# A change to a kernel

A Trainium2 kernel in Tile for eight cores. Each change is traced through the code before it is run; then its result is given, and at the end why.

## The reference

~~~python
import numpy as np
import jax
import jax.numpy as jnp
def _softmax(x, axis=-1):
    return jax.nn.softmax(x, axis=axis)
def _gelu(x):
    return jax.nn.gelu(x, approximate=True)
def _silu(x):
    return jax.nn.silu(x)
def _sigmoid(x):
    return jax.nn.sigmoid(x)
def _layernorm(x, axis=-1, eps=1e-05):
    m = jnp.mean(x, axis=axis, keepdims=True)
    v = jnp.var(x, axis=axis, keepdims=True)
    return (x - m) / jnp.sqrt(v + eps)
def _scatter_add(tgt, idx, src, axis=0):
    return tgt.at[idx].add(src)
def _segment_sum(src, seg, n):
    return jax.ops.segment_sum(src, seg, n)
kernel_name = 'mk_flamingo_gated_d1_seqx_r4_4d35fd'
def setup_float32(seed: int=0):
    np.random.seed(seed)
    _w = jnp.asarray
    def _rec_inputs():
        import jax
        import jax.numpy as jnp
        _rk = jax.random.key(0)
        x = 7.22e-05 + 1 * jax.random.normal(jax.random.fold_in(_rk, 1), (16, 128, 512), jnp.float32)
        _lenS = 128 - jax.random.randint(jax.random.fold_in(_rk, 7), (16,), 0, max(1, 128 // 4) + 1, jnp.int32)
        _lenS2 = 128 - jax.random.randint(jax.random.fold_in(_rk, 8), (16,), 0, max(1, 128 // 4) + 1, jnp.int32)
        _ctx_2048P = jax.random.normal(jax.random.fold_in(_rk, 11), (16, 16, 512), jnp.float32)
        _ctx_2048c = jax.random.dirichlet(jax.random.fold_in(_rk, 511), 0.3 * jnp.ones((16,), jnp.float32), (16, 128))
        _ctx_2048t = jnp.einsum('bsk,bkd->bsd', _ctx_2048c, _ctx_2048P)
        _ctx_2048t = _ctx_2048t * jax.lax.rsqrt(jnp.mean(jnp.square(_ctx_2048t)) + 1e-12) * 0.953939
        ctx_2048 = 4.13588e-05 + 0.999923 * (_ctx_2048t + 0.3 * jax.random.normal(jax.random.fold_in(_rk, 611), (16, 128, 512), jnp.float32))
        _g = jax.random.normal(jax.random.fold_in(_rk, 9001), (2, 1), jnp.float32)
        _g = jnp.sign(_g) * jnp.maximum(jnp.abs(_g), 1.0) + (_g == 0) * 1.0
        g_xattn = _g[0]
        g_ffn = _g[1]
        return (x, ctx_2048, g_xattn, g_ffn)
    x, ctx_2048, g_xattn, g_ffn = _rec_inputs()
    def _L0_xattn_setup():
        import jax, jax.numpy as jnp
        import numpy as np
        N_HEAD = 8
        key = jax.random.key(0)
        k1, k2, k3 = jax.random.split(key, 3)
        b, d, m = (4, 256, 512)
        c, n = (256, 512)
        q = jax.random.normal(k1, (b, d, m), dtype=jnp.float32)
        k = jax.random.normal(k2, (d // d * b, d, n), dtype=jnp.float32).reshape(b, d, n)
        v = jax.random.normal(k3, (b, c, n), dtype=jnp.float32)
        return {'q': q, 'k': k, 'v': v}
    _L0_xattn_all = _L0_xattn_setup()
    _L0_xattn_in = {k: v for k, v in _L0_xattn_all.items() if k in ()}
    del _L0_xattn_all
    def _L0_ffn_setup():
        import jax, jax.numpy as jnp
        import numpy as np
        B, S, H = (2, 256, 512)
        E, F = (16, 256)
        TOP_K = 4
        SH_F = 1408
        key = jax.random.key(0)
        ks = jax.random.split(key, 9)
        sc = 0.02
        return {'hidden_states': jax.random.normal(ks[0], (B, S, H), dtype=jnp.float32), 'w_router': jax.random.normal(ks[1], (H, E), dtype=jnp.float32) * sc, 'w_gate': jax.random.normal(ks[2], (E, H, F), dtype=jnp.float32) * sc, 'w_up': jax.random.normal(ks[3], (E, H, F), dtype=jnp.float32) * sc, 'w_down': jax.random.normal(ks[4], (E, F, H), dtype=jnp.float32) * sc, 'w_sh_gate': jax.random.normal(ks[5], (H, SH_F), dtype=jnp.float32) * sc, 'w_sh_up': jax.random.normal(ks[6], (H, SH_F), dtype=jnp.float32) * sc, 'w_sh_down': jax.random.normal(ks[7], (SH_F, H), dtype=jnp.float32) * sc, 'w_sh_expert_gate': jax.random.normal(ks[8], (H, 1), dtype=jnp.float32) * sc}
    _L0_ffn_all = _L0_ffn_setup()
    _L0_ffn_in = {k: v for k, v in _L0_ffn_all.items() if k in ('w_router', 'w_gate', 'w_up', 'w_down', 'w_sh_gate', 'w_sh_up', 'w_sh_down', 'w_sh_expert_gate')}
    del _L0_ffn_all
    return {'x': x, 'ctx_2048': ctx_2048, 'g_xattn': g_xattn, 'g_ffn': g_ffn, 'L0_ffn_w_router': _L0_ffn_in['w_router'], 'L0_ffn_w_gate': _L0_ffn_in['w_gate'], 'L0_ffn_w_up': _L0_ffn_in['w_up'], 'L0_ffn_w_down': _L0_ffn_in['w_down'], 'L0_ffn_w_sh_gate': _L0_ffn_in['w_sh_gate'], 'L0_ffn_w_sh_up': _L0_ffn_in['w_sh_up'], 'L0_ffn_w_sh_down': _L0_ffn_in['w_sh_down'], 'L0_ffn_w_sh_expert_gate': _L0_ffn_in['w_sh_expert_gate']}
def reference_float32(x, ctx_2048, g_xattn, g_ffn, L0_ffn_w_router, L0_ffn_w_gate, L0_ffn_w_up, L0_ffn_w_down, L0_ffn_w_sh_gate, L0_ffn_w_sh_up, L0_ffn_w_sh_down, L0_ffn_w_sh_expert_gate):
    import jax
    import jax.numpy as jnp
    def _L0_xattn_ref(q, k, v):
        import jax, jax.numpy as jnp
        import numpy as np
        N_HEAD = 8
        b, d, m = q.shape
        c = v.shape[1]
        h = N_HEAD
        qh = q.reshape(b * h, d // h, m)
        kh = k.reshape(b * h, d // h, -1)
        vh = v.reshape(b * h, c // h, -1)
        scale = 1.0 / jnp.sqrt(jnp.asarray(d // h, dtype=q.dtype))
        qk = jnp.einsum('bdm,bdn->bmn', qh, kh) * scale
        sm = jax.nn.softmax(qk, axis=-1)
        ret = jnp.einsum('bmn,bcn->bcm', sm, vh)
        return ret.reshape(b, c, m)
    def _L0_ffn_ref(hidden_states, w_router, w_gate, w_up, w_down, w_sh_gate, w_sh_up, w_sh_down, w_sh_expert_gate):
        import jax, jax.numpy as jnp
        import numpy as np
        B, S, H = (2, 256, 512)
        E, F = (16, 256)
        TOP_K = 4
        SH_F = 1408
        b, s, h = hidden_states.shape
        x = hidden_states.reshape(-1, h)
        router_logits = x @ w_router
        probs = jax.nn.softmax(router_logits, axis=-1)
        topk_w, topk_ids = jax.lax.top_k(probs, TOP_K)
        topk_w = topk_w / jnp.sum(topk_w, axis=-1, keepdims=True)
        combine = jnp.sum(jax.nn.one_hot(topk_ids, E, dtype=x.dtype) * topk_w[..., None], axis=1)
        g = jnp.einsum('th,ehf->tef', x, w_gate)
        u = jnp.einsum('th,ehf->tef', x, w_up)
        act = jax.nn.silu(g) * u
        act = act * combine[:, :, None]
        moe_out = jnp.einsum('tef,efh->th', act, w_down)
        sg = jax.nn.silu(x @ w_sh_gate) * (x @ w_sh_up)
        shared = sg @ w_sh_down
        gate = jax.nn.sigmoid(x @ w_sh_expert_gate)
        out = moe_out + gate * shared
        return out.reshape(b, s, h)
    x = x + jnp.tanh(g_xattn[0]) * _L0_xattn_ref(_layernorm(x, axis=-1), ctx_2048, ctx_2048)
    x = x + jnp.tanh(g_ffn[0]) * _L0_ffn_ref(_layernorm(x, axis=-1), L0_ffn_w_router, L0_ffn_w_gate, L0_ffn_w_up, L0_ffn_w_down, L0_ffn_w_sh_gate, L0_ffn_w_sh_up, L0_ffn_w_sh_down, L0_ffn_w_sh_expert_gate)
    return x
_drawn_inputs = setup_float32
def setup_float32(seed=0):
    import zlib
    import numpy as np
    out = dict(_drawn_inputs(seed))
    spreads = {}
    factors = {'L0_ffn_w_router': 4.691,
     'L0_ffn_w_gate': 4.178,
     'L0_ffn_w_up': 4.091,
     'L0_ffn_w_down': 4.087,
     'L0_ffn_w_sh_expert_gate': 8.0}
    for name, (base, spread) in spreads.items():
        noise = np.random.default_rng([zlib.crc32(name.encode()), seed]).standard_normal(out[name].shape)
        drawn = base * np.exp(spread * noise) if base else spread * noise
        out[name] = jnp.asarray(drawn.astype(out[name].dtype))
    for name, factor in factors.items():
        out[name] = (out[name] * factor).astype(out[name].dtype)
    return out
def setup_inputs():
    return {k: jnp.asarray(v).astype(jnp.bfloat16) for k, v in setup_float32(0).items()}
def reference(**inputs):
    out = reference_float32(**{k: v.astype(jnp.float32) for k, v in inputs.items()})
    return jax.tree.map(lambda v: v.astype(jnp.bfloat16), out)
~~~

## The kernel

This version passes the check below.

~~~python
import concourse.bass as bass
import concourse.tile as tile
from concourse import mybir
from concourse.libnrt import PhysicalAddress, get_dma_mask_from_physical, logical_to_physical_core_id
from concourse.masks import make_identity
BF = mybir.dt.bfloat16
F32 = mybir.dt.float32
I32 = mybir.dt.int32
ALU = mybir.AluOpType
ACT = mybir.ActivationFunctionType
GROUP = [list(range(8))]
NB, P, M = 2, 128, 512
E, F, SF = 16, 256, 1408
KT = 4
NSF = SF // 128
EPS = 1e-5
HM = 256
C = 96
SAFE = -1.0
T = NB * P
MAGIC = 0x5F3759DF - (2 << 23)
def input_shard_spec():
    ax = ("core_a", "core_b", "hbm")
    return {"x": (ax, None, None), "ctx_2048": (ax, None, None)}
def kernel(tc, ins, outs):
    nc = tc.nc
    out = outs[0]
    mult, add, sub = ALU.mult, ALU.add, ALU.subtract
    with (
        tc.sbuf_pool(name="wts", bufs=1) as wp,
        tc.sbuf_pool(name="cst", bufs=1) as cp,
        tc.sbuf_pool(name="work", bufs=2) as kp,
        tc.psum_pool(name="ps", bufs=1) as pp,
        tc.manual_schedule(engines={mybir.EngineType.PE}),
    ):
        cnt = [0]
        chk = [mybir.EngineType.PE, mybir.EngineType.DVE, mybir.EngineType.Activation]
        def bank(i, shape, dt=F32):
            cnt[0] += 1
            return pp.tile(shape, dt, name=f"bk{cnt[0]}", offset=2048 * i)
        x_sb = [cp.tile([P, M], BF, name=f"x{b}") for b in range(NB)]
        c_sb = [cp.tile([P, M], BF, name=f"c{b}") for b in range(NB)]
        gates = cp.tile([P, 2], BF, name="gates")
        wr = cp.tile([P, KT, 17], BF, name="wr")
        for b in range(NB):
            nc.sync.dma_start(out=x_sb[b][:], in_=ins["x"][b])
            nc.scalar.dma_start(out=c_sb[b][:], in_=ins["ctx_2048"][b])
        nc.sync.dma_start(out=gates[:, 0:1], in_=ins["g_xattn"].rearrange("(o k) -> o k", o=1).broadcast_to([P, 1]))
        nc.sync.dma_start(out=gates[:, 1:2], in_=ins["g_ffn"].rearrange("(o k) -> o k", o=1).broadcast_to([P, 1]))
        nc.sync.dma_start(out=wr[:, :, 0:16], in_=ins["L0_ffn_w_router"].rearrange("(k p) e -> p k e", p=P))
        nc.sync.dma_start(out=wr[:, :, 16:17], in_=ins["L0_ffn_w_sh_expert_gate"].rearrange("(k p) e -> p k e", p=P),
                          allow_slow_non_contiguous=True)
        wsgu = wp.tile([P, 2, KT, SF], BF, name="wsgu", tag="wsgu")
        wsd = wp.tile([P, NSF, M], BF, name="wsd", tag="wsd")
        nc.sync.dma_start(out=wsgu[:, 0], in_=ins["L0_ffn_w_sh_gate"].rearrange("(k p) f -> p k f", p=P))
        nc.sync.dma_start(out=wsgu[:, 1], in_=ins["L0_ffn_w_sh_up"].rearrange("(k p) f -> p k f", p=P))
        nc.sync.dma_start(out=wsd[:], in_=ins["L0_ffn_w_sh_down"].rearrange("(k p) f -> p k f", p=P))
        wg = wp.tile([P, E, KT, F], BF, name="wg")
        wu = wp.tile([P, E, KT, F], BF, name="wu")
        wd = wp.tile([P, E, 2, M], BF, name="wd")
        for e in range(E):
            nc.sync.dma_start(out=wg[:, e], in_=ins["L0_ffn_w_gate"][e].rearrange("(k p) f -> p k f", p=P))
            nc.sync.dma_start(out=wu[:, e], in_=ins["L0_ffn_w_up"][e].rearrange("(k p) f -> p k f", p=P))
            nc.sync.dma_start(out=wd[:, e], in_=ins["L0_ffn_w_down"][e].rearrange("(k p) f -> p k f", p=P))
        warm = cp.tile([P, 1], F32, name="warm")
        nc.vector.memset(warm[:], 0.0)
        nc.scalar.activation(warm[:], warm[:], ACT.Tanh)
        pidx = cp.tile([P, 1], I32, name="pidx")
        nc.gpsimd.iota(pidx[:], [[0, 1]], base=0, channel_multiplier=1)
        pbit = cp.tile([P, 1], I32, name="pbit")
        nc.vector.tensor_scalar(pbit[:], pidx[:], 16, None, op0=ALU.bitwise_and)
        mask = [cp.tile([P, 1], F32, name=f"mask{p}") for p in range(2)]
        nc.vector.tensor_scalar(mask[1][:], pbit[:], 1.0 / 16, None, op0=mult)
        lead = [nc.vector.tensor_scalar(mask[0][:], pbit[:], -1.0 / 16, 1.0, op0=mult, op1=add)]
        nhalf = cp.tile([P, 1], F32, name="nhalf")
        nc.gpsimd.memset(nhalf[:], -0.5)
        ones = [cp.tile([P, 32], BF, name=f"ones{p}") for p in range(2)]
        vt = [[cp.tile([P, KT, 4, 32], BF, name=f"vt{b}{p}") for p in range(2)] for b in range(NB)]
        ident = cp.tile([P, P], BF, name="ident")
        make_identity(nc, ident[:])
        for p in range(2):
            nc.gpsimd.memset(ones[p][:], 0.0)
            nc.gpsimd.memset(ones[p][:, 16 * p:16 * p + 16], 1.0)
        for p in range(2):
            nc.gpsimd.memset(vt[0][p][:], 0.0)
        tg = cp.tile([P, 2], F32, name="tg")
        tgh = cp.tile([P, 1], F32, name="tgh")
        def rsqrt(var, tag):
            ve = kp.tile([P, 1], F32, name="ve" + tag)
            nc.vector.tensor_scalar(ve[:], var, EPS, None, op0=add)
            rs = kp.tile([P, 1], F32, name="rs" + tag)
            nc.gpsimd.tensor_tensor(rs[:], ve[:], nhalf[:], op=ALU.pow)
            return rs
        q = [cp.tile([P, M], BF, name=f"q{b}") for b in range(NB)]
        km = [[cp.tile([P, M], BF, name=f"km{b}{p}") for p in range(2)] for b in range(NB)]
        q2 = [cp.tile([P, M], BF, name=f"q2{b}") for b in range(NB)]
        qs = [[q[b], q2[b]] for b in range(NB)]
        kone = [None]
        def behind(inst, other):
            tc.add_manual_dep(inst.ins, other.ins.name,
                              mybir.DependencyInfo(mybir.DependencyClass.NoSync, mybir.DependencyReason.DATA),
                              reason="order of the queue")
        def prep(b):
            st = kp.tile([P, 6], F32, name="sta")
            first = nc.vector.bn_stats(st[:], x_sb[b][:])
            behind(first, lead[0])
            mv = kp.tile([P, 2], F32, name="mva")
            nc.vector.bn_aggr(mv[:], st[:])
            rs = rsqrt(mv[:, 1:2], "a")
            k0 = nc.vector.tensor_scalar(km[b][0][:], c_sb[b][:], mask[0][:], None, op0=mult)
            lead[0] = nc.vector.tensor_scalar(q[b][:], x_sb[b][:], mv[:, 0:1], rs[:], op0=sub, op1=mult)
            if b == 0:
                behind(k0, first)
            k1 = nc.vector.tensor_scalar(km[b][1][:], c_sb[b][:], mask[1][:], None, op0=mult)
            behind(k1, lead[0])
            kone[0] = k1
            nc.gpsimd.tensor_copy(q2[b][:], q[b][:])
        def vprep(b):
            tp = bank(7, [P, KT, 4, 32], BF)
            for n in range(KT):
                nc.tensor.transpose(tp[:, n].rearrange("p a b -> p (a b)"), c_sb[b][:, n * P:(n + 1) * P], ident[:])
            for p in range(2):
                lead[0] = nc.vector.tensor_copy(vt[b][p][:, :, :, 16 * p:16 * p + 16], tp[:, :, :, 16 * p:16 * p + 16])
                behind(lead[0], kone[0])
        x1 = [cp.tile([P, M], F32, name=f"x1{b}") for b in range(NB)]
        xn = [cp.tile([P, M], BF, name=f"xn{b}") for b in range(NB)]
        xnT = cp.tile([P, KT, T], BF, name="xnT")
        st2 = [cp.tile([P, 2, 6], F32, name=f"st2{b}") for b in range(NB)]
        ok = cp.tile([1, 1], I32, name="ok")
        hblk = cp.tile([P, 8], BF, name="hblk")
        bq = cp.tile([P, NB, 2], F32, name="bq")
        def bounds(b):
            for j, t in enumerate((q[b], c_sb[b])):
                behind(nc.vector.tensor_reduce(bq[:, b, j:j + 1], t[:], axis=mybir.AxisListType.X, op=ALU.max,
                                               apply_absolute_value=True), kone[0])
        def decide(bk):
            pr = kp.tile([P, NB], BF, name="bpr")
            nc.vector.scalar_tensor_tensor(pr[:], bq[:, :, 0], 0.25, bq[:, :, 1], op0=mult, op1=mult)
            ps = bank(bk, [1, NB, 8])
            for b in range(NB):
                nc.tensor.matmul(ps[:, b], lhsT=pr[:, b:b + 1], rhs=hblk[:], start=True, stop=True)
            mx = kp.tile([1, 1], F32, name="bmx")
            nc.vector.tensor_reduce(mx[:], ps[:].rearrange("p a b -> p (a b)"), axis=mybir.AxisListType.X, op=ALU.max)
            nc.vector.tensor_scalar(ok[:], mx[:], SAFE, None, op0=ALU.is_le)
        def true_max():
            srow = [kp.tile([P, 1], F32, name=f"srow{p}", bufs=1) for p in range(2)]
            lowb = kp.tile([P, 1], I32, name="lowb", bufs=1)
            nc.vector.tensor_scalar(lowb[:], pidx[:], 15, None, op0=ALU.bitwise_and)
            for p in range(2):
                nc.vector.tensor_scalar(srow[p][:], lowb[:], 1.5, mask[1 - p][:], op0=ALU.is_le, op1=mult)
            for b in range(NB):
                nm = [xnT[:, :, p * P:(p + 1) * P] for p in range(2)]
                for p in range(2):
                    nc.vector.memset(nm[p], 0.0)
                    for g in range(4):
                        for mt in range(KT):
                            ps = bank(7, [P, M])
                            nc.tensor.matmul(ps[:], lhsT=q[b][32 * g:32 * g + 32, mt * P:(mt + 1) * P],
                                             rhs=km[b][p][32 * g:32 * g + 32, :], start=True, stop=True)
                            mx = kp.tile([P, 1], F32, name="tmx")
                            nc.vector.tensor_reduce(mx[:], ps[:], axis=mybir.AxisListType.X, op=ALU.max)
                            j = 32 * g + 16 * (1 - p)
                            nc.vector.tensor_scalar(nm[p][:, mt, j:j + 1], mx[:], -1.0, None, op0=mult)
                            nc.vector.scalar_tensor_tensor(nm[p][:, mt, j + 1:j + 2], mx[:], -1.0, nm[p][:, mt, j:j + 1],
                                                           op0=mult, op1=sub)
                for p in (1, 0):
                    tp = bank(7, [P, KT, P], BF)
                    for mt in range(KT):
                        nc.tensor.transpose(tp[:, mt], nm[p][:, mt, :], ident[:])
                    nc.vector.scalar_tensor_tensor(qs[b][p][:], q[b][:], mask[p][:], tp[:].rearrange("p a b -> p (a b)"),
                                                   op0=mult, op1=add)
                    nc.vector.tensor_scalar(km[b][p][:], km[b][p][:], srow[p][:], None, op0=add)
        pairs = [(b, h, p, n) for b in range(NB) for h in range(2) for p in range(2) for n in range(2)]
        sbank = [0]
        exps = []
        def emit_s(pr, into=None):
            b, h, p, npair = pr
            res = []
            for gp in range(2):
                ps = bank(2 * (sbank[0] % 3), [P, 2, M])
                sbank[0] += 1
                for n2 in range(2):
                    n = 2 * npair + n2
                    for j in range(2):
                        g = 2 * gp + j
                        nc.tensor.matmul(ps[:, j, n2 * HM:(n2 + 1) * HM],
                                         lhsT=km[b][p][32 * g:32 * g + 32, n * P:(n + 1) * P],
                                         rhs=qs[b][p][32 * g:32 * g + 32, h * HM:(h + 1) * HM], start=True, stop=True)
                if into is None:
                    pt = kp.tile([P, 2, M], BF, name="pt", tag="pt", bufs=4)[:]
                else:
                    pt = into[gp]
                exps.append(nc.scalar.activation(pt, ps[:], ACT.Exp, scale=0.25))
                res.append(pt)
            return res
        ab = {}
        def emit_pv(pr, pts, bk=6):
            b, h, p, npair = pr
            if p == 0 and npair == 0:
                ab[bk] = bank(bk, [P, 2, HM])
            for k in (1, 0):
                for gp in range(2):
                    for n2 in range(2):
                        n = 2 * npair + n2
                        for j in range(2):
                            g = 2 * gp + j
                            w = vt[b][p][:, n, g, :] if k == 0 else ones[p][:]
                            nc.tensor.matmul(ab[bk][32 * g:32 * g + 32, k, :], lhsT=w,
                                             rhs=pts[gp][:, j, n2 * HM:(n2 + 1) * HM],
                                             start=(k == 1 and p == 0 and n == 0), stop=(p == 1 and n == KT - 1),
                                             tile_position=(0, 32 * g), skip_group_check=True)
        def post_half(b, h, bk=6):
            last = b == NB - 1 and h == 1
            if last:
                o, sm = ab[bk][:, 0], ab[bk][:, 1]
            else:
                sb = kp.tile([P, 2, HM], F32, name="sb", bufs=1)
                nc.vector.tensor_copy(sb[:], ab[bk][:])
                o, sm = sb[:, 0], sb[:, 1]
            tt = kp.tile([P, HM], F32, name="tt", tag="tt", bufs=1)
            nc.vector.transpose(tt[:], sm)
            rc = kp.tile([P, 8, 2], F32, name="rc")
            nc.vector.reciprocal(rc[:], tt[:].rearrange("p (b s r) -> p b s r", b=8, s=2)[:, :, :, 0])
            r2 = kp.tile([P, 8, 2, 16], F32, name="r2", tag="r2", bufs=1)
            nc.vector.tensor_scalar(r2[:], rc[:].unsqueeze(3).broadcast_to([P, 8, 2, 16]), tg[:, 0:1], None, op0=mult)
            rr = kp.tile([P, HM], F32, name="rr", tag="tt", bufs=1)
            nc.vector.transpose(rr[:], r2[:].rearrange("p b s r -> p (b s r)"))
            on = kp.tile([P, HM], F32, name="on", tag="r2", bufs=1)
            nc.vector.tensor_tensor(on[:], o, rr[:], op=mult)
            cols = slice(h * HM, (h + 1) * HM)
            nc.vector.tensor_tensor(x1[b][:, cols], on[:], x_sb[b][:, cols], op=add)
            nc.vector.bn_stats(st2[b][:, h], x1[b][:, cols])
        def post_norm(b):
            mv = kp.tile([P, 2], F32, name="mvf")
            nc.vector.bn_aggr(mv[:], st2[b][:])
            rs = rsqrt(mv[:, 1:2], "f")
            nc.vector.tensor_scalar(xn[b][:], x1[b][:], mv[:, 0:1], rs[:], op0=sub, op1=mult)
        def post_tr(b, bk):
            tp = bank(bk, [P, KT, P], BF)
            for k in range(KT):
                nc.tensor.transpose(tp[:, k], xn[b][:, k * P:(k + 1) * P], ident[:])
            nc.vector.tensor_copy(xnT[:, :, b * P:(b + 1) * P], tp[:])
        comb = [cp.tile([P, E], BF, name=f"comb{b}") for b in range(NB)]
        msk = [cp.tile([P, E], BF, name=f"msk{b}") for b in range(NB)]
        pms = [cp.tile([P, E], BF, name=f"pm{b}") for b in range(NB)]
        fits = cp.tile([1, 1], I32, name="fits")
        G = [cp.tile([P, E, C], BF, name=f"G{b}") for b in range(NB)]
        GT = cp.tile([C, NB, E, P], BF, name="GT")
        wsl = cp.tile([C, E], F32, name="wsl")
        gate = [cp.tile([P, 1], F32, name=f"gt{b}") for b in range(NB)]
        def router(b, bk):
            lg = bank(bk, [P, 17])
            for k in range(KT):
                nc.tensor.matmul(lg[:], lhsT=xnT[:, k, b * P:(b + 1) * P], rhs=wr[:, k, :], start=k == 0, stop=k == KT - 1)
            ls = kp.tile([P, 17], F32, name="ls")
            nc.vector.tensor_copy(ls[:], lg[:])
            m8 = kp.tile([P, 8], F32, name="m8")
            nc.vector.max(m8[:], ls[:, 0:16])
            nc.vector.tensor_scalar(msk[b][:], ls[:, 0:16], m8[:, 3:4], None, op0=ALU.is_ge)
            nm = kp.tile([P, 1], F32, name="nm")
            nc.vector.tensor_scalar(nm[:], m8[:, 0:1], -1.0, None, op0=mult)
            ex = kp.tile([P, 16], F32, name="ex")
            nc.scalar.activation(ex[:], ls[:, 0:16], ACT.Exp, bias=nm[:])
            th = kp.tile([P, 1], F32, name="th")
            nc.scalar.activation(th[:], ls[:, 16:17], ACT.Tanh, scale=0.5)
            def weights():
                em = kp.tile([P, 16], F32, name="em")
                es = kp.tile([P, 1], F32, name="es")
                nc.vector.scalar_tensor_tensor(em[:], ls[:, 0:16], m8[:, 3:4], ex[:], op0=ALU.is_ge, op1=mult, accum_out=es[:])
                er = kp.tile([P, 1], F32, name="er")
                nc.vector.reciprocal(er[:], es[:])
                nc.vector.tensor_scalar(comb[b][:], em[:], er[:], tgh[:], op0=mult, op1=mult)
                g1 = kp.tile([P, 1], F32, name="g1")
                nc.vector.tensor_scalar(g1[:], th[:], 1.0, 0.5, op0=add, op1=mult)
                nc.vector.tensor_scalar(gate[b][:], g1[:], tgh[:], None, op0=mult)
            return weights
        def positions(b, bk):
            ps2 = bank(bk, [P, 2 * E])
            ps = ps2[:, 0:E]
            nc.tensor.matmul(ps, lhsT=ustr[:], rhs=msk[b][:], start=True, stop=b == 0)
            if b == 1:
                nc.tensor.matmul(ps, lhsT=uall[:], rhs=msk[0][:], start=False, stop=True)
                for b2 in range(NB):
                    nc.tensor.matmul(ps2[0:1, E:2 * E], lhsT=uall[:, 0:1], rhs=msk[b2][:], start=b2 == 0, stop=b2 == 1)
            pm = pms[b]
            nc.vector.scalar_tensor_tensor(pm[:], msk[b][:], -128.0, ps, op0=mult, op1=add)
            for e0 in (0, 8):
                nc.vector.tensor_tensor(G[b][:, e0:e0 + 8], pm[:, e0:e0 + 8].unsqueeze(2).broadcast_to([P, 8, C]),
                                        iot[:].unsqueeze(1).broadcast_to([P, 8, C]), op=ALU.is_equal)
            if b == 1:
                cm = kp.tile([1, 1], F32, name="cm")
                nc.vector.tensor_reduce(cm[:], ps2[0:1, E:2 * E], axis=mybir.AxisListType.X, op=ALU.max)
                nc.vector.tensor_scalar(fits[:], cm[:], float(C), None, op0=ALU.is_le)
        def gtrans(b, hf, bk):
            tp = bank(bk, [C, 8, P], BF)
            for e in range(8):
                nc.tensor.transpose(tp[:, e], G[b][:, 8 * hf + e, :], ident[:])
            nc.any.tensor_copy(GT[:, b, 8 * hf:8 * hf + 8, :], tp[:])
        def wslot(bk):
            ps = bank(bk, [C, E])
            for e in range(E):
                for b in range(NB):
                    nc.tensor.matmul(ps[:, e:e + 1], lhsT=G[b][:, e, :], rhs=comb[b][:, e:e + 1], start=b == 0, stop=b == 1)
            nc.vector.tensor_copy(wsl[:], ps[:])
        def gather(e):
            ps = bank(4 + e % 2, [P, KT, C])
            for k in range(KT):
                for b in range(NB):
                    nc.tensor.matmul(ps[:, k], lhsT=xn[b][:, k * P:(k + 1) * P], rhs=G[b][:, e, :], start=b == 0, stop=b == 1)
            xg = kp.tile([P, KT, C], BF, name="xg", bufs=3)
            nc.vector.tensor_copy(xg[:], ps[:])
            return xg
        def glu(act, gps, ups, shape, tag):
            th = kp.tile(shape, BF, name="th" + tag, tag="th" + tag)
            nc.scalar.activation(th[:], gps, ACT.Tanh, scale=0.5)
            sg = kp.tile(shape, BF, name="sg" + tag, tag="sg" + tag)
            nc.vector.scalar_tensor_tensor(sg[:], th[:], 1.0, gps, op0=add, op1=mult)
            nc.vector.tensor_tensor(act, sg[:], ups, op=mult)
        NU = (NSF + 1) // 2
        sacts = {}
        def sh_gu(u, b, bk):
            nf = min(2, NSF - 2 * u)
            gu = bank(bk, [P, 2, 2, P])
            for w in range(2):
                for f in range(nf):
                    i = 2 * u + f
                    for k in range(KT):
                        nc.tensor.matmul(gu[:, w, f], lhsT=wsgu[:, w, k, i * P:(i + 1) * P],
                                         rhs=xnT[:, k, b * P:(b + 1) * P], start=k == 0, stop=k == KT - 1)
            a = kp.tile([P, 2, P], BF, name="ash", tag="ash", bufs=7)
            glu(a[:, 0:nf], gu[:, 0, 0:nf], gu[:, 1, 0:nf], [P, nf, P], "s")
            sacts[u, b] = a
        def sh_down(u, b, acc):
            for f in range(min(2, NSF - 2 * u)):
                i = 2 * u + f
                nc.tensor.matmul(acc[:], lhsT=sacts[u, b][:, f], rhs=wsd[:, i, :], start=i == 0, stop=i == NSF - 1)
        def sh_add(b, acc):
            nc.vector.scalar_tensor_tensor(x1[b][:], acc[:], gate[b][:], x1[b][:], op0=mult, op1=add)
        ustr = cp.tile([P, P], BF, name="ustr")
        uall = cp.tile([P, P], BF, name="uall")
        iot = cp.tile([P, C], BF, name="iot")
        prep(0)
        pend = None
        wts0 = [None]
        okr = [None]
        def mid(i):
            if i == 1:
                prep(1)
                for p in range(2):
                    nc.gpsimd.memset(vt[1][p][:], 0.0)
                nc.gpsimd.memset(ustr[:], 1.0)
                nc.gpsimd.affine_select(out=ustr[:], in_=ustr[:], pattern=[[1, P]], compare_op=ALU.is_gt,
                                        fill=0.0, base=0, channel_multiplier=-1)
                nc.gpsimd.memset(uall[:], 1.0)
                nc.gpsimd.memset(hblk[:], 1.0)
                nc.gpsimd.affine_select(out=hblk[:], in_=hblk[:], pattern=[[-16, 8]], compare_op=ALU.is_ge,
                                        fill=0.0, base=0, channel_multiplier=1)
                nc.gpsimd.affine_select(out=hblk[:], in_=hblk[:], pattern=[[16, 8]], compare_op=ALU.is_ge,
                                        fill=0.0, base=15, channel_multiplier=-1)
                nc.gpsimd.iota(iot[:], [[1, C]], base=-128, channel_multiplier=0, allow_small_or_imprecise_dtypes=True)
                behind(nc.scalar.activation(tg[:], gates[:], ACT.Tanh), exps[0])
                nc.vector.tensor_scalar(tgh[:], tg[:, 1:2], 0.5, None, op0=mult)
            elif i == 2:
                bounds(0)
                bounds(1)
                vprep(1)
            elif i == 3:
                decide(7)
            elif i == 4:
                okr[0] = nc.values_load(ok[:], engines=chk, min_val=0, max_val=1,
                                        skip_runtime_bounds_check_because="a comparison result is 0 or 1")
                with tc.If(okr[0] == 0, preferred_fallthrough_block=False):
                    true_max()
            elif i == 6:
                with tc.If(okr[0] == 0, preferred_fallthrough_block=False):
                    redo(0)
            elif i == 8:
                with tc.If(okr[0] == 0, preferred_fallthrough_block=False):
                    redo(1)
                post_norm(0)
            elif i == 10:
                post_tr(0, 7)
            elif i == 11:
                wts0[0] = router(0, 7)
            elif i == 12:
                wts0[0]()
                sh_gu(0, 0, 7)
            elif i == 13:
                positions(0, 7)
            elif i == 14:
                sh_gu(1, 0, 7)
            elif i == 15:
                sh_gu(2, 0, 7)
        def redo(h):
            into = [G[j][:].rearrange("p e c -> p (e c)")[:, 0:2 * M].rearrange("p (a m) -> p a m", a=2) for j in range(2)]
            for pr in pairs[4 * h:4 * h + 4]:
                emit_pv(pr, emit_s(pr, into), 7)
            post_half(0, h, 7)
        for i, pr in enumerate(pairs):
            pts = emit_s(pr)
            if i == 0:
                vprep(0)
            else:
                emit_pv(*pend)
                if pend[0][2:] == (1, 1):
                    post_half(pend[0][0], pend[0][1])
            mid(i)
            pend = (pr, pts)
        emit_pv(*pend)
        post_half(1, 1)
        post_norm(1)
        sacc = [None, None]
        sacc[0] = bank(0, [P, M])
        sh_gu(3, 0, 2)
        sh_gu(4, 0, 3)
        sh_gu(5, 0, 4)
        for u in range(3):
            sh_down(u, 0, sacc[0])
        gtrans(0, 0, 5)
        for u in range(3, NU):
            sh_down(u, 0, sacc[0])
        post_tr(1, 7)
        wts1 = router(1, 5)
        sh_gu(0, 1, 2)
        wts1()
        gtrans(0, 1, 4)
        sh_gu(1, 1, 3)
        positions(1, 6)
        sh_add(0, sacc[0])
        sacc[1] = bank(1, [P, M])
        sh_gu(2, 1, 2)
        sh_down(0, 1, sacc[1])
        sh_gu(3, 1, 3)
        sh_down(1, 1, sacc[1])
        gtrans(1, 0, 7)
        sh_gu(4, 1, 2)
        sh_down(2, 1, sacc[1])
        gtrans(1, 1, 6)
        xgs = {0: gather(0)}
        sh_gu(5, 1, 3)
        sh_down(3, 1, sacc[1])
        wslot(7)
        xgs[1] = gather(1)
        def ex_gu(e, xg):
            gu = bank(2 + e % 2, [P, 2, 2, C])
            for w, W in ((0, wg), (1, wu)):
                for f in range(2):
                    for k in range(KT):
                        nc.tensor.matmul(gu[:, w, f], lhsT=W[:, e, k, f * P:(f + 1) * P], rhs=xg[:, k, :],
                                         start=k == 0, stop=k == KT - 1)
            a = kp.tile([P, 2, C], BF, name="aex", bufs=3)
            glu(a[:], gu[:, 0], gu[:, 1], [P, 2, C], "e")
            return a
        def ex_down(e, a):
            ps = bank(6 + e % 2, [C, M])
            for f in range(2):
                nc.tensor.matmul(ps[:], lhsT=a[:, f, :], rhs=wd[:, e, f, :], start=f == 0, stop=f == 1)
            if e % 2 == 0:
                ypair[0] = kp.tile([C, 2, M], BF, name="y", tag="pt" if e < 8 else "y", bufs=4)
            y = ypair[0][:, e % 2]
            nc.scalar.activation(y, ps[:], ACT.Copy, scale=wsl[:, e:e + 1])
            return y
        def spill():
            cr = [kp.tile([P, E], F32, name=f"cr{b}", bufs=1) for b in range(NB)]
            for b in range(NB):
                nc.vector.scalar_tensor_tensor(cr[b][:], pms[b][:], float(C - 128), comb[b][:], op0=ALU.is_ge, op1=mult)
            with tc.For_i(0, E) as e:
                one = bass.ds(e, 1)
                a = []
                for f in range(2):
                    gu = bank(2 + f, [P, 2, T])
                    for w, W in ((0, wg), (1, wu)):
                        for k in range(KT):
                            nc.tensor.matmul(gu[:, w], lhsT=W[:, one, k, f * P:(f + 1) * P].rearrange("p o f -> p (o f)"),
                                             rhs=xnT[:, k, :], start=k == 0, stop=k == KT - 1)
                    a.append(kp.tile([P, 2, P], BF, name="ash", tag="ash", bufs=7)[:].rearrange("p a b -> p (a b)"))
                    glu(a[f], gu[:, 0], gu[:, 1], [P, T], "s")
                for b in range(NB):
                    ps = bank(4 + b, [P, M])
                    for f in range(2):
                        nc.tensor.matmul(ps[:], lhsT=a[f][:, b * P:(b + 1) * P],
                                         rhs=wd[:, one, f, :].rearrange("p o f -> p (o f)"), start=f == 0, stop=f == 1)
                    nc.vector.scalar_tensor_tensor(x1[b][:], ps[:], cr[b][:, one], x1[b][:], op0=mult, op1=add)
        acts, ys, ypair = {}, {}, [None]
        acts[0] = ex_gu(0, xgs[0])
        sh_down(4, 1, sacc[1])
        sh_down(5, 1, sacc[1])
        sh_add(1, sacc[1])
        for e in range(E):
            if e + 2 < E:
                xgs[e + 2] = gather(e + 2)
            if e + 1 < E:
                acts[e + 1] = ex_gu(e + 1, xgs[e + 1])
            if e == E - 2:
                fitr = nc.values_load(fits[:], min_val=0, max_val=1,
                                         skip_runtime_bounds_check_because="a comparison result is 0 or 1")
            if e == E - 1:
                with tc.If(fitr == 0, preferred_fallthrough_block=False):
                    spill()
            ys[e] = ex_down(e, acts[e])
        NP = 4
        every = wp.tile([P, NP, 8, HM], BF, name="every", tag="wsgu")
        mine = wp.tile([P, NP, HM], BF, name="mine", tag="wsd")
        for i in range(NP):
            b, h = i // 2, i % 2
            acc = bank((0, 1, 2, 3)[i], [P, HM])
            for e in range(E):
                nc.tensor.matmul(acc[:], lhsT=GT[:, b, e, :], rhs=ys[e][:, h * HM:(h + 1) * HM], start=e == 0, stop=e == E - 1)
            nc.vector.tensor_tensor(mine[:, i], acc[:], x1[b][:, h * HM:(h + 1) * HM], op=add)
        ov = out.rearrange("(r b) p (h f) -> b h p r f", b=NB, h=2)
        with tc.collective(replica_groups=GROUP, shared_outs=[every[:]], sems=NP) as cc:
            for arm in tc.SwitchCoreId([mybir.EngineType.Pool, mybir.EngineType.SP]):
                me = arm.logical % 8
                base = arm.logical - me
                phys = [logical_to_physical_core_id(base + r, arm.node_id_4) for r in range(8)]
                if me == 0:
                    total = sum(bin(get_dma_mask_from_physical(phys[r], phys[0])).count("1") for r in range(1, 8))
                    cc.wait_entry_barrier(synchronizes=[])
                    for i in range(NP):
                        nc.sync.dma_start(out=ov[i // 2, i % 2, :, 0, :], in_=mine[:, i])
                        cc.wait_inc(cc.sems[i], total, acquire=[every[:, i]])
                        nc.sync.dma_start(out=ov[i // 2, i % 2, :, 1:8, :], in_=every[:, i, 1:8])
                else:
                    pa = PhysicalAddress.from_phys(phys[0], node_id=arm.node_id_4)
                    for i in range(NP):
                        cc.remote_dma(every[:, i, me], mine[:, i], remote_sem=cc.sems[i], pid=pa.pnc, routing_id=pa.rid,
                                      dma_engine_mask=get_dma_mask_from_physical(phys[me], phys[0]))
~~~

## The check

Each version is built for the chip and then run in the instruction-level simulator with its race detector on. The run must end, and the outputs must be finite and agree with the reference within bounds. A version can fail by a data race, a semaphore race, a deadlock, NaN or inf, wrong values, a read of memory that it has not written, or a refusal by the build. The simulator fills memory that was never written with NaN and refuses most reads of bytes that still belong to an earlier tile. Tile gives a tile its slot at its first write; tiles of one tag take their slots in the order in which the code first writes them, while other ready work may be reordered; a deadlock over slots is found when the kernel is built. The race detector takes semaphore waits and drains, with what follows from them, as order. Queue order serves between TensorE's matmuls and transposes, except in the row-tile case below; on another engine it does not order a compute instruction's write after an earlier compute instruction's read, whatever the distance. It also counts as data races, when nothing orders them, two engines on one PSUM bank and 32-partition quadrant, reads included; two matmuls from different row tiles of one tiling mode into one bank and quadrant; and two Pool instructions in which different Q7 cores both read or both write the same 16 partitions, the cores being counted from each operand's start partition. A wait on an engine's compute instruction covers its earlier compute instructions. Most reads of SBUF or PSUM bytes last written under another tensor's name are refused, padding included.

## Change 1, to the kernel above

~~~diff
--- before.py
+++ after.py
@@ -72,6 +72,8 @@
         mask = [cp.tile([P, 1], F32, name=f"mask{p}") for p in range(2)]
         nc.vector.tensor_scalar(mask[1][:], pbit[:], 1.0 / 16, None, op0=mult)
         lead = [nc.vector.tensor_scalar(mask[0][:], pbit[:], -1.0 / 16, 1.0, op0=mult, op1=add)]
+        b81 = cp.tile([P, 1], F32, name="b81")
+        nc.vector.memset(b81[:], 81.0)
         nhalf = cp.tile([P, 1], F32, name="nhalf")
         nc.gpsimd.memset(nhalf[:], -0.5)
         ones = [cp.tile([P, 32], BF, name=f"ones{p}") for p in range(2)]
@@ -190,7 +192,7 @@
                     pt = kp.tile([P, 2, M], BF, name="pt", tag="pt", bufs=4)[:]
                 else:
                     pt = into[gp]
-                exps.append(nc.scalar.activation(pt, ps[:], ACT.Exp, scale=0.25))
+                exps.append(nc.scalar.activation(pt, ps[:], ACT.Exp, scale=0.25, bias=b81[:]))
                 res.append(pt)
             return res
         ab = {}
~~~

### Trace

1. Hunk 1 adds `b81 = cp.tile([P, 1], F32, name="b81")` and `nc.vector.memset(b81[:], 81.0)`: a 4-byte-per-partition constant in a bufs=1 pool under a new tag. Hunk 2 adds `bias=b81[:]` to the Exp in `emit_s`, which writes `pt` (tag "pt", bufs=4) or `into[gp]` (views of `G[0]`, `G[1]`) from pair banks 0/2/4. No shape, bank or semaphore is altered.

2. Is the operand legal and written in time? The Trainium skill's ScalarE page gives `func(scale * in + bias)` with bias as a `[128,1]` pointer operand; `b81` is fp32 in SBUF on 128 partitions. Its memset precedes `prep(0)` and every `emit_s`. The tracked write-to-read dependency supplies the wait on DVE. Nothing else writes the tile. Ordering and space close here.

3. What does the value do? Every weight is multiplied by e^81, about 1.5e35. fp32 and bf16 end near 3.4e38, that is e^88.7. One weight therefore overflows when its scaled score exceeds 7.72. A column sum overflows when the sum of exp(score) exceeds about 2260. The common factor cancels in o / sm only while both stay finite.

4. Which scores reach the Exp? `SAFE = -1.0`, and `mx` is a maximum of products of absolute maxima, so `is_le` gives 0. `okr[0] == 0` holds and `true_max`, `redo(0)` and `redo(1)` run. `true_max` is emitted in `mid(4)`, after `emit_s(pairs[4])`. Trips i=0..4 therefore use raw `q`, `q2` and `km`; later trips use scores with the maximum taken off.

5. Shifted path, trips 5 to 15 and both redos: a weight is at most about e^81. With 512 keys a sum is at most 7.7e37, below 3.4e38. A typical sum of a few to some tens of units gives 1e36 to 6e36; its reciprocal, about 1e-37 to 1e-36, is still normal, and `tg` of size about 0.76 or more keeps it so. The argument near 81 has an fp32 step of 8e-6, far below bf16 rounding. This path gives the right values.

6. Raw path, trips 0 to 4: can it overflow? Scores are a 16-term dot product times 0.25 and have variance near 1 on average. With variance 1 exactly, the mean of exp is 1.65 and a sum is 845, below 2260.

7. That average is too kind. `ctx_2048` mixes 16 prototypes by a Dirichlet of 0.3, so the 16 rows of a head are correlated by roughly 0.25, and their largest covariance eigenvalue is near 5. A query with component 2.7 or more along that direction has score variance about 7.3*5/16 + 0.7 = 3. Then 512*exp(1.5) is about 2300, past the limit. Under one percent of queries lie there, yet 512 queries times 8 heads leave tens per core. Single scores above 7.72 are also likely among ten million.

8. What follows in those trips? `emit_pv(pairs[0])` at i=1 starts accumulating bank 6, and `post_half(0, 0)` runs after `emit_pv(pairs[3])` at i=4. Infinite sums appear there in `ab[6]`, then in `sb` and `tt`; the reciprocal turns them to 0 and infinity times 0 makes NaN in `on`, `x1[0]` and `st2[0]`. An infinite `pt` also meets the zero columns of `vt` and `ones`, which gives NaN.

9. Does it reach the output? `redo(0)` at i=6 recomputes pairs 0 to 3 in bank 7, and `post_half(0, 0, 7)` rewrites `x1[0]` and `st2[0]` for h=0; `redo(1)` covers h=1 before `post_norm(0)`. Bank 6 restarts with `start=` at p=0, n=0. `G` is rewritten by `positions`. So non-finite values are discarded, and `out` itself should be finite and correct.

10. The printed lines do not show how strictly the simulator treats a discarded infinity. The listed failure covers NaN or inf on the way as well as in an output, and steps 7 and 8 put them on the way.

11. Forecast: no race, space or build fault is expected. The first fault to be met is an infinity in the raw pass of batch 0, in the Exp output or the bank 6 sums, before any redo. The alternative is a pass, should only final outputs be held finite, since the redo replaces all of it.

Verdict before the run: it produces NaN or inf (chance of passing: 36 in 100).

### Result

The version produced NaN or inf.

~~~text
concourse.bass_interp.WorkerFailure: Worker process crashed during simulation: 1 (exit code 1), 2 (exit code 1), 3 (exit code 1), 4 (exit code 1), 5 (exit code 1), 6 (exit code 1), 7 (exit code 1), 8 (exit code 1)
Worker 1 raised bass_rust.NonfiniteError: unnamed has 3 nonfinite elements, 0.03662109375%
(The other workers' errors are in this exception's `raised`, and on stderr.)
~~~

## Trying a fix

Steps 7, 8 and 11 found this fault. The message's 3 elements at 0.03662109375% make 8192, one 32 by 256 `emit_pv` output. Sum rows would overflow in sixteens, so it is likely a `k == 0` product of unshifted batch 0 weights carrying e^81.

~~~diff
--- before.py
+++ after.py
@@ -193,5 +193,6 @@
                 else:
                     pt = into[gp]
-                exps.append(nc.scalar.activation(pt, ps[:], ACT.Exp, scale=0.25, bias=b81[:]))
+                lift = {} if into is None and b == 0 else {"bias": b81[:]}
+                exps.append(nc.scalar.activation(pt, ps[:], ACT.Exp, scale=0.25, **lift))
                 res.append(pt)
             return res
~~~

Only the first pass over batch 0 loses the bias, as in the passing kernel. Both redos and batch 1 keep 81 after `true_max`, so each weight is at most about 1.5e35. Each half of a batch has one factor throughout, which cancels. 512 keys give at most 7.7e37; expected sums under 200 keep reciprocals normal. The remaining risk is a second non-finite value in the shifted passes, which seems small. Chance of passing: 90 in 100.

The patched version passed the check.

The run confirms that the simulation stays finite and the outputs agree once `lift` is empty in the first pass over batch 0; the patched version was not run on a chip. It does not show which product overflowed. The patch cures the fault: the overflowing values are no longer made. It gives up the bias in 8 of the 24 `emit_s` calls. A smaller constant in `nc.vector.memset(b81[:], 81.0)` is another, untested place.

## Why change 1 failed

The rule that decides the case is that a nonfinite value can stop the run, even one that is later overwritten; the failing run supplies it. Before the change the Exp had no bias, so raw scores had the whole fp32 range above their exponentials. On a chip these infinities are overwritten: `SAFE = -1.0` forces both redos, which restart the accumulation in bank 7 and rewrite `x1[0]` and `st2[0]` before `post_norm(0)`. There only the checker objects.

The trace in hindsight. The forecast was right. Steps 3 and 4 decided it: raw scores in trips 0 to 4, with room for only e^7.72.

Step 7 is false in "yet 512 queries times 8 heads": only h=0 is raw throughout, 256 queries by 8 heads, 2048 rows. Trip 4 adds 256 queries for 4 heads over 256 keys. The step's spread of scores was an estimate.

Step 8 names "Infinite sums" as what `post_half` turns to NaN, while the reported overflow is likely in the value rows, caught before `post_half`. Step 11's "in the Exp output or the bank 6 sums" likely misses the place in the same way; its raw pass of batch 0 holds. Step 3 spoke of weights and column sums and did not count the factor that the `ctx_2048` values add.

Step 10's doubt is settled: a discarded nonfinite value can stop the run, as it did here. The patched version supports step 5 for the redos and batch 1 only, since it has no bias in trips 5 to 7. Step 5's "right values" also does not hold for the sums of trip 5 in bank 6, which join the raw weights of trip 4 and are discarded. Step 4 is loose: `mx` is a maximum of sums of such products over a head's 16 rows, and its conclusion holds.

To carry over. When a constant bias is added to an exponential, check the headroom of the weights and of their weighted sums on every path that runs, including a speculative pass whose result is later overwritten, since this check can stop at nonfinite intermediates.
